# A change to a kernel

A Trainium2 kernel in raw Bass. Each change is traced through the code before it is run; then its result is given, and at the end why.

## The inputs

The reference program's inputs, by name, type and shape:

~~~text
L0_attn_x: float32 [32, 512, 256]
L0_attn_dn_g: float32 [256]
L0_attn_dn_b: float32 [256]
L0_attn_gates_w: float32 [256, 768]
L0_attn_gates_b: float32 [768]
L0_attn_lr_w: float32 [256, 1]
L0_attn_lr_b: float32 [1]
L0_attn_out_w: float32 [256, 256]
L0_attn_out_b: float32 [256]
L0_attn_mn_g: float32 [256]
L0_attn_mn_b: float32 [256]
L0_attn_w1: float32 [256, 256]
L0_attn_b1: float32 [256]
L0_attn_w2: float32 [256, 256]
L0_attn_b2: float32 [256]
L0_ffn_w_gate: int32 [768, 256]
L0_ffn_w_up: int32 [768, 256]
L0_ffn_w_down: int32 [256, 768]
~~~

## The kernel

This version passes the check below. Parts that the changes do not touch are left out, as marked.

~~~python
from contextlib import ExitStack
import concourse.bass as bass
from concourse import mybir
ALU = mybir.AluOpType
ACT = mybir.ActivationFunctionType
F32 = mybir.dt.float32
F32R = mybir.dt.float32r
I32 = mybir.dt.int32
P = 128
EPS = 1e-5
QUANT = 1.0 / 127.0
SUB = 32
A0, A1, A2, S0, FG, FU, FO0, FO1 = range(8)
# ... lines 14 to 17 left out
def delta_block_kernel(nc, x, dn_g, dn_b, gates_w, gates_b, lr_w, lr_b, out_w, out_b, mn_g, mn_b,
# ... lines 19 to 21 left out
    TB, CB, HB = T // P, C // P, H // P
    LOWER = TB * (TB - 1) // 2
    OFF = LOWER * P
    GCOL = {(1, 0): 0, (2, 0): P, (2, 1): 2 * P, (3, 0): 3 * P, (3, 1): 4 * P, (3, 2): 5 * P}
    GW = OFF + TB * P
    S_S, S_B, S_R1, S_SH, S_LR = range(5)
    NSUB = T // SUB
    GROUP = P // NSUB
    SLOTS = NS // GROUP
    QPB = P // SUB
    assert TB == 4 and CB == 2 and NS % GROUP == 0 and NS >= 3
    xhT_d = nc.dram_tensor("xhT_scratch", [NS, P, 2 * CB * T], F32, kind="Internal").ap()
    gg_d = nc.dram_tensor("gg_scratch", [NS, P, GW], F32, kind="Internal").ap()
    low_d = nc.dram_tensor("low_scratch", [NS * NSUB, SUB * SUB], F32, kind="Internal").ap()
    inv_d = nc.dram_tensor("inv_scratch", [NS * NSUB, SUB * SUB], F32, kind="Internal").ap()
    invT_d = nc.dram_tensor("invT_scratch", [NS * NSUB, SUB * SUB], F32, kind="Internal").ap()
    x_v = x.rearrange("n (j p) c -> n p j c", p=P)
    out_v = out.rearrange("n (j p) c -> n p j c", p=P)
    low_v = low_d.rearrange("(n j a) (r c) -> n a r j c", j=TB, a=QPB, c=SUB)
    inv_v = inv_d.rearrange("(n j a) (r c) -> n a r j c", j=TB, a=QPB, c=SUB)
    invT_v = invT_d.rearrange("(n j a) (r c) -> n a r j c", j=TB, a=QPB, c=SUB)
    low_slot = low_d.rearrange("(s l) e -> s l e", l=P)
    inv_slot = inv_d.rearrange("(s l) e -> s l e", l=P)
    invT_slot = invT_d.rearrange("(s l) e -> s l e", l=P)
    INV_STEPS = 2 + 2 * (SUB - 1)
    with ExitStack() as ctx:
        def sb(name, shape, dt=F32, c=ctx):
            return c.enter_context(nc.sbuf_tensor(name, shape, dt))
        held = []
        def sem(name):
            held.append(nc.alloc_semaphore(name=name))
            return held[-1]
        def sems(name, n):
            return [sem(f"{name}{k}") for k in range(n)]
        def end_program():
            nc.clear_and_free_semaphores(held)
            held.clear()
            nc.all_engine_barrier()
        ps = ctx.enter_context(nc.psum_tensor("ps", [P, 8, 512], F32))
        ident = sb("ident", [P, P])
        upper = sb("upper", [P, P])
        eps4 = sb("eps4", [P, TB])
        mhalf4 = sb("mhalf4", [P, TB])
        zero4 = sb("zero4", [P, TB])
        one4 = sb("one4", [P, TB])
        b1f = sb("b1f", [P, CB])
        def pair(name, shape, c=ctx):
            return sb(name + "_hi", shape, F32R, c=c), sb(name + "_lo", shape, F32R, c=c)
        wqk2 = pair("wqk", [P, CB, C])
        wvo2 = pair("wvo", [P, CB, C])
        w12 = pair("w1", [P, CB, C])
        w22 = pair("w2", [P, CB, C])
        bo_bc = sb("bo_bc", [P, C])
        b2_bc = sb("b2_bc", [P, C])
        wgT = sb("wgT", [P, CB, H], F32R)
        wuT = sb("wuT", [P, CB, H], F32R)
        wdT = sb("wdT", [P, HB, C], F32R)
        xt = sb("xt", [P, TB, C])
        xh = sb("xh", [P, TB, C])
        xhT = sb("xhT", [P, 2, CB, T], F32R)
        xhT2 = xhT[:, 0, :, :], xhT[:, 1, :, :]
        gg = sb("gg", [P, GW])
        xinv = sb("xinv", [P, TB, P])
        xT32 = sb("xT32", [P, TB, P])
# ... lines 86 to 103 left out
        def lows_stored(eng, n):
            for q in range(2):
                eng.wait_ge(low_out[q], 16 * QPB * ((n + 1 - q) // 2))
# ... lines 107 to 109 left out
        def split_matmul(pe, dst, a2, a_at, b2, b_at, start, stop, before=None, **kw):
# ... lines 111 to 122 left out
        def invert_step(eng, lanes, m, q):
            low, inv, tmp, low_in, zeroed_, dinv, scaled_, prod, subd = lanes
            low3 = low[:, :].rearrange("p (r c) -> p r c", c=SUB)
            inv3 = inv[:, :].rearrange("p (r c) -> p r c", c=SUB)
            inv_diag = inv[:, 0:SUB * SUB:SUB + 1]
            if q == 0:
                eng.wait_ge(zeroed_, m + 1)
                eng.wait_ge(low_in, 16 * (m + 1))
                eng.reciprocal(inv_diag, low[:, 0:SUB * SUB:SUB + 1]).then_inc(dinv, 1)
                return
            if q == 1:
                eng.wait_ge(dinv, m + 1)
                eng.tensor_tensor(low3, low3, inv_diag.unsqueeze(2).broadcast_to([P, SUB, SUB]), ALU.mult).then_inc(scaled_, 1)
                return
            j, half = (q - 2) // 2, q % 2
            n, w = SUB - 1 - j, j + 1
            t3 = tmp[:, 0:n * w].rearrange("p (r c) -> p r c", c=w)
            if half == 0:
                if j == 0:
                    eng.wait_ge(scaled_, m + 1)
                wait(eng, subd, m * (SUB - 1) + j)
                eng.tensor_tensor(t3, low3[:, j + 1:SUB, j:j + 1].broadcast_to([P, n, w]),
                                  inv3[:, j:j + 1, 0:w].broadcast_to([P, n, w]), ALU.mult).then_inc(prod, 1)
            else:
                eng.wait_ge(prod, m * (SUB - 1) + j + 1)
                eng.tensor_tensor(inv3[:, j + 1:SUB, 0:w], inv3[:, j + 1:SUB, 0:w], t3,
                                  ALU.subtract).then_inc(subd, 1)
        def invert_flip(eng, lanes, m, done):
            low, inv, subd = lanes[0], lanes[1], lanes[-1]
            eng.wait_ge(subd, (SUB - 1) * (m + 1))
            eng.tensor_copy(low[:, :].rearrange("p (r c) -> p r c", c=SUB),
                            inv[:, :].rearrange("p (r c) -> p c r", c=SUB)).then_inc(done, 1)
        def lane_sems(tag):
            return tuple(sem(what + tag) for what in ("low_in", "inv_zero", "dinv", "low_scaled", "prod", "subd"))
        def load_diag(sp, n, done):
            diag = bass.AP(tensor=gg_d.tensor, offset=gg_d[n].offset + OFF, ap=[[GW + 1, P], [P, TB], [1, 1]])
            with nc.allow_non_contiguous_dma(reason="one diagonal"):
                sp.dma_start(dg[:, :].unsqueeze(2), diag).then_inc(done, 16)
        def key_scales(pool, n, loaded_, n_loaded, made, count):
# ... lines 162 to 166 left out
            pool.tensor_tensor(r, dg[:, :], ri, ALU.mult).then_inc(made[1], 1)
            pool.tensor_tensor(l_, scal[:, n, S_LR, :], ri, ALU.mult)
            pool.wait_ge(made[1], count)
            pool.tensor_tensor(s_, scal[:, n, S_S, :], r, ALU.mult)
            pool.tensor_tensor(b_, scal[:, n, S_B, :], r, ALU.mult).then_inc(made[2], 1)
        def keep_busy(pe, bank, count):
            for _ in range(count):
                pe.matmul(ps[:, bank, 0:P], ones[:, :], ones[:, :], start=True, stop=True)
# ... lines 175 to 177 left out
        def row(v):
            return v.rearrange("(a c) -> a c", a=1)
        dcol = sb("dcol", [P, 2, CB])
        with ExitStack() as pre:
            KW = C + 2
            wall = sb("wallk", [P, CB, KW], c=pre)
            brow = sb("browk", [1, 2], c=pre)
            diff = sb("diff", [P, CB], c=pre)
            diff_bc = sb("diff_bc", [P, CB, P], c=pre)
            wg = sb("wgk", [P, CB, C], c=pre)
            kcol = sb("kcol", [P, CB], c=pre)
            kbias = sb("kbias", [P, 2, CB], c=pre)
            spare = sb("spare", [P, TB], c=pre)
            lrow = sb("lrow", [P, 2], c=pre)
            wlr = sb("wlr", [P, CB, 2], c=pre)
            wkT = sb("wkT", [P, CB, C], c=pre)
            s2 = pair("s", [P, CB, C], c=pre)
            pT = [sb(f"pT{q}", [P, 2, CB, 2 + T], F32R, c=pre) for q in range(2)]
            pT2 = [(t[:, 0, :, :], t[:, 1, :, :]) for t in pT]
            pT0 = [sb(f"pT0{q}", [P, CB, 2 + P], c=pre) for q in range(2)]
            pads, loaded = sem("pads"), sem("loaded")
            ones_set, zeroed, minus = sem("ones_set"), sem("zeroed"), sem("minus")
            diff_done, diff_bc_done = sem("diff_done"), sem("diff_bc_done")
            wg_done, kcol_ps, kcol_done = sem("wg_done"), sem("kcol_ps"), sem("kcol_done")
            kbias_done = sem("kbias_done")
            lrow_ps, lrow_done, wlr_done = sem("lrow_ps"), sem("lrow_done"), sem("wlr_done")
            wkT_ps, wkT_ev, s_ps, s_hi, s_lo = sem("wkT_ps"), sem("wkT_ev"), sem("s_ps"), sem("s_hi"), sem("s_lo")
            lr_hi, lr_lo = sem("lr_hi"), sem("lr_lo")
            id_done, x32_zero = sem("id_done"), sem("x32_zero")
            T0, P0, G0 = 0, 2, 4
            def setup_sp(sp):
                load_x(sp, 0)
                with nc.allow_non_contiguous_dma(reason="a few columns, once"):
                    sp.dma_start(wall[:, :, 0:C], gates_v[:, :, C:2 * C]).then_inc(loaded, 16)
                    sp.dma_start(dcol[:, 0, :], col(dn_g)).then_inc(loaded, 16)
                    sp.dma_start(dcol[:, 1, :], col(dn_b)).then_inc(loaded, 16)
                    sp.dma_start(kbias[:, 0, :], col(gates_b)[:, CB:2 * CB]).then_inc(loaded, 16)
                    sp.wait_ge(pads, 2)
                    sp.dma_start(wall[:, :, C:C + 1], lr_w.rearrange("(k p) o -> p k o", p=P)).then_inc(loaded, 16)
                    sp.dma_start(brow[:, 0:1], row(lr_b)).then_inc(loaded, 16)
            def setup_pool(pool):
                pool.memset(wall[:, :, C:KW], 0.0).then_inc(pads, 1)
                pool.memset(brow[:, :], 0.0).then_inc(pads, 1)
                pool.memset(ones[:, :], 1.0).then_inc(ones_set, 1)
                pool.wait_ge(ones_set, 1)
                pool.affine_select(out=ident[:, :], in_=ones[:, :], compare_op=ALU.is_equal, fill=0.0,
                                   base=0, pattern=[[-1, P]], channel_multiplier=1).then_inc(id_done, 1)
                pool.memset(upper[:, :], 0.0).then_inc(zeroed, 1)
                pool.wait_ge(zeroed, 1)
                for a in range(QPB - 1):
                    pool.memset(upper[a * SUB:(a + 1) * SUB, (a + 1) * SUB:P], -1.0).then_inc(minus, 1)
                pool.wait_ge(minus, QPB - 1)
                pool.memset(eps4[:, :], EPS)
                pool.memset(mhalf4[:, :], -0.5)
                pool.memset(zero4[:, :], 0.0)
                pool.memset(one4[:, :], 1.0)
                pool.memset(xinv[:, :, :], 0.0).then_inc(x32_zero, 1)
                pool.memset(xT32[:, :, :], 0.0).then_inc(x32_zero, 1)
                pool.wait_ge(x32_zero, 2)
                pool.wait_ge(id_done, 1)
            def setup_dve(dve):
                dve.wait_ge(ones_set, 1)
                dve.wait_ge(loaded, 6 * 16)
                dve.tensor_tensor(diff[:, :], dcol[:, 1, :], dcol[:, 0, :], ALU.subtract).then_inc(diff_done, 1)
                dve.wait_ge(diff_done, 1)
                for k in range(CB):
                    dve.tensor_scalar(diff_bc[:, k, :], ones[:, :], diff[:, k:k + 1], None,
                                      ALU.mult).then_inc(diff_bc_done, 1)
                for k in range(CB):
                    dve.tensor_scalar(wg[:, k, :], wall[:, k, 0:C], dcol[:, 0, k:k + 1], None, ALU.mult).then_inc(wg_done, 1)
                dve.tensor_scalar(kbias[:, 1, :], kbias[:, 0, :], 1.0 / C, None, ALU.mult).then_inc(kbias_done, 1)
            def setup_kcol(dve):
                dve.wait_ge(kbias_done, 1)
                dve.wait_ge(kcol_ps, 1)
                dve.scalar_tensor_tensor(out=kcol[:, :], in0=ps[:, P0, 0:CB], scalar=1.0 / C, in1=kbias[:, 1, :],
                                         op0=ALU.mult, op1=ALU.add).then_inc(kcol_done, 1)
            def setup_lr(dve):
                dve.wait_ge(lrow_ps, 1)
                dve.tensor_scalar(lrow[:, :], ps[:, P0 + 1, 0:2], 1.0 / C, None, ALU.mult).then_inc(lrow_done, 1)
                dve.wait_ge(lrow_done, 1)
                for k in range(CB):
                    dve.scalar_tensor_tensor(out=wlr[:, k, :], in0=wall[:, k, C:KW], scalar=dcol[:, 0, k:k + 1],
                                             in1=lrow[:, :], op0=ALU.mult, op1=ALU.add).then_inc(wlr_done, 1)
# ... lines 261 to 274 left out
            def setup_act(act):
                act.wait_ge(ones_set, 1)
# ... lines 277 to 285 left out
            def setup_pe(pe):
                pe.wait_ge(ones_set, 1)
                keep_busy(pe, G0 + 3, 14)
                pe.wait_ge(loaded, 6 * 16)
                pe.wait_ge(ones_set, 1)
# ... lines 291 to 326 left out
            pT_ps, pT_hi, pT_lo = sems("pT_ps", CB), sems("pT_hi", CB), sems("pT_lo", CB)
# ... lines 328 to 334 left out
            def store_gram(sp, n):
# ... lines 336 to 338 left out
                for a in range(QPB):
                    sp.dma_start(low_v[n][a], ggk[n % 2][a * SUB:(a + 1) * SUB, OFF:GW].rearrange("p (j c) -> p j c", c=P)
                                 [:, :, a * SUB:(a + 1) * SUB]).then_inc(low_out[n % 2], 16)
# ... lines 342 to 391 left out
            def stored(eng, n):
                wait(eng, gg_out[n % 2], 16 * (n // 2))
                wait(eng, low_out[n % 2], 16 * QPB * (n // 2))
            def act_g(act, n):
# ... lines 396 to 399 left out
                act.activation(scal[:, n, S_LR, 2:4].unsqueeze(2), grams[:, 2:4, 0:1], ACT.Copy).then_inc(g_act, 1)
            def dve_g(dve, n):
# ... lines 402 to 407 left out
                dve.tensor_copy(scal[:, n, S_LR, 0:2].unsqueeze(2), grams[:, 0:2, 0:1]).then_inc(g_dve, 1)
# ... lines 409 to 437 left out
            def act_pT(act, n):
                for k in range(CB):
                    act.wait_ge(pT_ps[k], n + 1)
# ... lines 441 to 466 left out
            def norms(pool, n):
# ... lines 468 to 471 left out
                pool.tensor_scalar(L[0], v, 1.0 + EPS, EPS * EPS, ALU.mult, ALU.add).then_inc(lstep[0], 1)
# ... lines 473 to 475 left out
                pool.tensor_tensor(L[1], s_, m, ALU.mult).then_inc(lstep[2], 1)
                pool.wait_ge(lstep[2], n + 1)
                pool.tensor_scalar(b_, L[1], -1.0, 1.0, ALU.mult, ALU.add).then_inc(ln_done, 1)
# ... lines 479 to 482 left out
                pool.tensor_tensor(L[3], m, r1, ALU.mult).then_inc(lstep[5], 1)
                pool.wait_ge(lstep[5], n + 1)
                pool.tensor_scalar(sh, L[3], -1.0, None, ALU.mult).then_inc(ln_rest, 1)
# ... lines 486 to 509 left out
            def pe_pT(pe, n):
                for m in range(CB):
                    wait(pe, pT_lo[m], n)
                    split_matmul(pe, ps[:, P0 + m, :], s2, [(slice(None), k, slice(m * P, (m + 1) * P)) for k in range(CB)],
                                 xhTk2[n % 3], [(slice(None), k, slice(None)) for k in range(CB)], True, True,
                                 before=None if m else lambda k: pe.wait_ge(xhT_lo[k], n + 1)).then_inc(pT_ps[m], 1)
            def pe_gram(pe, n):
                wait(pe, g_act, n)
                wait(pe, g_dve, n)
                def row(j, bank, at, c0, w, before=None):
                    return split_matmul(pe, ps[:, G0 + bank, at:at + w],
                                        xhTk2[n % 3], [(slice(None), k, slice(j * P, (j + 1) * P)) for k in range(CB)],
                                        pT2[n % 2], [(slice(None), k, slice(c0, c0 + w)) for k in range(CB)], True, True,
# ... lines 523 to 544 left out
            lanes0 = (sb("low0", [P, SUB * SUB], c=pre), sb("inv0", [P, SUB * SUB], c=pre),
                      sb("tmp0", [P, SUB // 2 * SUB // 2], c=pre)) + lane_sems("_first")
            inv_out, first_in, first_rho = sem("inv_out_first"), sem("first_in"), sems("first_rho", 3)
            FIRST = 2 * QPB + 4
# ... lines 549 to 608 left out
            def load_ints(sp, q):
# ... lines 610 to 612 left out
                else:
                    k, c0 = h % CB, h // CB * C
                    dst, src = wdi[:, k, c0:c0 + C], w_down[k * P:(k + 1) * P, c0:c0 + C]
                sp.dma_start(dst, src).then_inc(ints_in, 16)
            def load_first(sp):
# ... lines 618 to 625 left out
                for t, v in ((xinv, inv_v), (xT32, invT_v)):
                    for a in range(QPB):
                        sp.dma_start(t[a * SUB:(a + 1) * SUB, :, a * SUB:(a + 1) * SUB], v[0][a]).then_inc(first_in, 16)
# ... lines 629 to 635 left out
            def prep_dve(dve, q):
                if q == 0:
                    dve.wait_ge(bqv_done, 1)
                    dve.wait_ge(w_shift_ps, 1)
                    dve.scalar_tensor_tensor(out=qcol[:, :], in0=ps[:, T0 + 1, 0:QV // P], scalar=1.0 / C, in1=bqv[:, 1, :],
                                             op0=ALU.mult, op1=ALU.add).then_inc(w_shift_done, 1)
# ... lines 642 to 688 left out
            def prep_evicted(pe, q):
                if 0 <= q < SPLIT_AT:
                    done, count = ((w_shift_done, 1), (b1_sb, 1), (tq_done, 1), (tq_done, 2), (vo_done, 1), (qk_done, 1))[q]
                    pe.wait_ge(done, count)
            def prep_pe(pe, q):
# ... lines 694 to 708 left out
                if q in (2, 3):
                    pe.wait_ge(scaled, CB)
                    for m in range(CB):
                        for k in range(CB):
                            c0 = (q - 2) * C + m * P
                            mm = pe.transpose(piece(CB * m + k), wscaled[:, k, c0:c0 + P], ident[:, :])
# ... lines 715 to 739 left out
                    keys_pool(pool)
                    pool.wait_ge(b1_done, 1)
                @block.vector
                def _(dve):
                    keys_dve(dve)
                    dve.wait_ge(w_split_done, len(whole))
                    dve.wait_ge(ints_f, 3)
                @block.scalar
                def _(act):
                    setup_act(act)
                    keys_act(act)
                    act.wait_ge(bo_done, 1)
                @block.tensor
                def _(pe):
                    setup_pe(pe)
                    keys_pe(pe)
            end_program()
        with ExitStack() as mc:
            def mb(name, shape, dt=F32):
                return sb(name, shape, dt, c=mc)
            p1 = mb("p1", [P, TB, P])
            REST = P - SUB
            wt = mb("wt", [P, TB, C])
            xhm2 = pair("xhm", [P, TB, C], c=mc)
            gl2 = pair("gl", [P, OFF], c=mc)
            z2 = pair("z", [P, TB, C], c=mc)
            bt2 = pair("bt", [P, CB, C], c=mc)
            e2 = pair("e", [P, CB, C], c=mc)
            m2 = mb("m2", [P, CB, C])
            m22 = pair("m2", [P, CB, C], c=mc)
            a0 = mb("a0", [P, TB, C])
            bs2, mv2, ls2, sc2 = mb("bs2", [P, TB, 6]), mb("mv2", [P, TB, 2]), mb("ls2", [P, 2, TB]), mb("sc2", [P, 2, TB])
            bs3, mv3, ls3, sc3 = mb("bs3", [P, TB, 6]), mb("mv3", [P, TB, 2]), mb("ls3", [P, 1, TB]), mb("sc3", [P, 2, TB])
            xh2T2 = pair("xh2T", [P, CB, T], c=mc)
            h12 = pair("h1", [P, CB, T], c=mc)
            xa = mb("xa", [P, TB, C])
            xh3T2 = pair("xh3T", [P, CB, T], c=mc)
            x3h, x3l = xh3T2
            h1 = hf
            hh = mb("hh", [P, HB, T], F32R)
            hl = mb("hl", [P, HB, T], F32R)
            lanes = (mb("low", [P, SUB * SUB]), mb("inv", [P, SUB * SUB]), mb("tmp", [P, SUB // 2 * SUB // 2])) + lane_sems("")
            inv_out = sem("inv_out")
            INV_EACH = 10
            assert INV_EACH * (GROUP - 1) > INV_STEPS and SLOTS >= 3
            inv_in, gg_in, xhT_in, dg_in, xin, out_st = sem("inv_in"), sem("gg_in"), sem("xhT_in"), sem("dg_in"), sem("xin"), sem("out_st")
            rho_made = sems("rho_made", 3)
            p1_zero, flipped = sem("p1_zero"), sem("flipped")
            pT_ps, pT_ev, xa_ps, xa_ev, xb_ps, xb_ev = (sem("pT_ps"), sem("pT_ev"), sem("x_a_ps"), sem("x_a_ev"),
# ... lines 789 to 793 left out
            m2_ps, m2_sum, m2_hi, m2_ev = sem("m2_ps"), sem("m2_sum"), sem("m2_hi"), sem("m2_ev")
            xhm_hi, xhm_lo, gl_hi, gl_lo = sem("xhm_hi"), sem("xhm_lo"), sem("gl_hi"), sem("gl_lo")
            y_ps, a0_ev = sems("y_ps", 2), sems("a0_ev", TB)
# ... lines 797 to 806 left out
            sg_ev, hf_ev, hh_ev, hl_ev = sems("sg_ev", HB), sems("hf_ev", HB), sems("hh_ev", HB), sems("hl_ev", HB)
            fo_ps, ot_ev = sems("fo_ps", 2), sems("ot_ev", 2)
            wt_ps, wt_ev = sem("wt_ps"), sem("wt_ev")
            FFN_STEPS = 3 * HB * CB // 4
            FREE = (FG, FU, FO0, FO1)
            def diag(j):
                return gg[:, OFF + j * P:OFF + (j + 1) * P]
            def blk(j):
                return slice(j * P, (j + 1) * P)
            def after(eng, sem, n, each=1):
                wait(eng, sem, min(n, NS) * each)
            def overlapped(body):
                def run(eng):
                    for i in range(NS):
                        slot, r = (i // GROUP, i % GROUP) if i < NS - GROUP else (None, None)
                        body(eng, i, True, i >= 1, i >= 2, slot, r)
                    body(eng, NS, False, True, True, None, None)
                    body(eng, NS + 1, False, False, True, None, None)
# ... lines 825 to 830 stand in the diff
                def pe_transposes(pe, banks, src, done):
                    for k in range(CB):
# ... lines 833 to 842 stand in the diff
                        after(pe, m2_sum, i)
                    rows = slice(f * SUB, (f + 1) * SUB)
                    for j in range(TB):
                        mm = pe.matmul(ps[j * SUB:(j + 1) * SUB, row_bank(f), 0:f * SUB], p1[:, j, rows],
                                       xinv[:, j, 0:f * SUB], start=True, stop=True)
                        mm.then_inc((xa_ps, xb_ps, x128_ps)[f - 1], 1)
                def pe_zstep(pe, i, j):
                    pe.wait_ge(w_ev[j], i + 1)
                    if j < TB - 1:
                        pe.wait_ge(z_ev[j + 1], i + 1)
                    else:
                        pe.wait_ge(x128_ev, i + 1)
                    pe.matmul(ps[:, A1, 0:C], xinv[:, j, :], wt[:, j, :], start=True, stop=True).then_inc(z_ps[j], 1)
                def pe_wstep(pe, i, j):
                    pe.wait_ge(z_ev[j + 1], i + 1)
                    if j < TB - 2:
                        pe.wait_ge(w_ev[j + 1], i + 1)
                    if j == TB - 2:
# ... lines 861 to 863 left out
                    split_matmul(pe, ps[:, A0, 0:C], gl2, [(slice(None), slice(c, c + P)) for c in cols],
                                 z2, [(slice(None), m, slice(None)) for m in later], True, True).then_inc(w_ps[j], 1)
                def pe_bt(pe, i, j):
# ... lines 867 to 869 left out
                    for m in range(CB):
                        mm = split_matmul(pe, ps[:, A2, m * C:(m + 1) * C], xhm2, [(slice(None), j, blk(m))],
                                          z2, [(slice(None), j, slice(None))], j == TB - 1 and m == 0, j == 0,
# ... lines 873 to 875 left out
                def pe_square(pe, bank, lhs, rhs, done):
                    for m in range(CB):
                        mm = split_matmul(pe, ps[:, bank, m * C:(m + 1) * C], lhs, [(slice(None), k, blk(m)) for k in range(CB)],
                                          rhs, [(slice(None), k, slice(None)) for k in range(CB)], True, True)
                    mm.then_inc(done, 1)
                def pe_tokens(pe, bank, half, lhs, rhs, done, before=None):
                    for q in range(2):
                        mm = split_matmul(pe, ps[:, bank, q * C:(q + 1) * C],
                                          lhs, [(slice(None), k, blk(2 * half + q)) for k in range(CB)],
                                          rhs, [(slice(None), k, slice(None)) for k in range(CB)], True, True,
                                          before=None if q else before)
                    mm.then_inc(done, 1)
                def pe_mlp1(pe, i, m):
                    for k in range(CB):
                        if m == 0:
                            pe.wait_ge(t2_ev[k], i)
                        mm = split_matmul(pe, ps[:, (FU, S0)[m], :], w12, [(slice(None), k, blk(m))],
                                          xh2T2, [(slice(None), k, slice(None))], k == 0, k == CB - 1)
                    mm.then_inc(m1_ps[m], 1)
                def pe_gate_up(pe, i, h):
                    if h == 0:
                        after(pe, ot_ev[0], i - 1)
                    else:
                        pe.wait_ge(sg_ev[h - 1], i)
                    for w, bank, done in ((wgT, FG, gate_ps), (wuT, up_bank(h), up_ps)):
                        if bank != FG:
# ... lines 902 to 905 left out
                            else:
                                after(pe, ot_ev[1], i - 1)
                        for k in range(CB):
                            if h == 0 and bank == FG:
                                pe.wait_ge(x3h_ev[k], i)
                                pe.wait_ge(x3l_ev[k], i)
                            for part in (x3h, x3l):
                                mm = pe.matmul(ps[:, bank, :], w[:, k, blk(h)], part[:, k, :],
                                               start=(k == 0 and part is x3h), stop=(k == CB - 1 and part is x3l))
                        mm.then_inc(done, 1)
# ... lines 916 to 937 left out
                LAST = (A0, A1, FO0, FO1)
                def pe_last(pe, i):
                    for blocks in (range(HB - 1), (HB - 1,)):
                        for j in range(TB):
                            for h in blocks:
                                for part, made in ((hh, hh_ev), (hl, hl_ev)):
                                    if j == 0:
                                        pe.wait_ge(made[h], i - 1)
                                    mm = pe.matmul(ps[:, LAST[j], 0:C], part[:, h, blk(j)], wdT[:, h, :],
                                                   start=(h == 0 and part is hh), stop=(h == HB - 1 and part is hl))
                            if j % 2 and h == HB - 1:
                                mm.then_inc(fo_ps[j // 2], 1)
                def pe_body(pe, i, att, mlp, down, m, r):
                    if i == NS + 1:
                        pe_last(pe, i)
                        return
                    if i == 1:
                        pe.wait_ge(wt_ev, FFN_STEPS)
# ... lines 956 to 963 stand in the diff
                        pe_down(pe, i, 0, range(HB - 1))
                    if att and not down:
                        if i == 1:
                            keep_busy(pe, S0, 21)
                        pe_row_block(pe, i, 1)
                        pe_weights(pe, i, 1)
                        if i == 1:
                            keep_busy(pe, S0, 7)
                        pe_row_block(pe, i, 2)
                        pe_weights(pe, i, 2)
                        if i == 1:
                            keep_busy(pe, S0, 6)
                    if mlp:
                        pe.wait_ge(xh2_first, i)
                        pe.wait_ge(xh2_done, i)
                        pe.wait_ge(xh2_rest, i)
                        for k in range(CB):
                            after(pe, x3h_ev[k], i - 1)
                            after(pe, x3l_ev[k], i - 1)
# ... lines 983 to 993 left out
                    if mlp:
                        after(pe, hf_ev[HB - 2], i - 1)
# ... lines 996 to 998 left out
                    if mlp:
                        after(pe, hf_ev[HB - 1], i - 1)
# ... lines 1001 to 1006 left out
                    if down:
                        after(pe, h1_ev[0], i)
# ... lines 1009 to 1037 left out
                    if mlp:
                        if not att:
                            keep_busy(pe, A0, 18)
# ... lines 1041 to 1053 left out
                    if att:
                        pe.wait_ge(bt_ev, i + 1)
                        pe_square(pe, A0, bt2, wvo2, e_ps)
# ... lines 1057 to 1060 left out
                    if att:
                        pe.wait_ge(e_ev, i + 1)
                        pe_square(pe, A1, wqk2, e2, m2_ps)
# ... lines 1064 to 1068 left out
                    if att:
                        pe.wait_ge(m2_ev, i + 1)
                        wait(pe, xhT_in, 16 * i)
                        pe_tokens(pe, A0, 0, xhT2, m22, y_ps[0])
                        pe_tokens(pe, A2, 1, xhT2, m22, y_ps[1])
# ... lines 1074 to 1081 left out
                def act_silu(act, i, h):
# ... lines 1083 to 1085 left out
                    else:
                        after(act, hf_ev[HB - 2 + h], i - 1)
# ... lines 1088 to 1091 left out
                def act_z(act, i, j):
                    act.wait_ge(z_ps[j], i + 1)
                    act.activation(z2[0][:, j, :], ps[:, A1, 0:C], ACT.Copy).then_inc(z_hi[j], 1)
                def act_hi(act, dst, banks, src, done, n):
                    for k in range(CB):
                        act.wait_ge(src[k], n)
                        act.activation(dst[:, k, :], ps[:, banks[k], :], ACT.Copy).then_inc(done[k], 1)
                def act_relu(act, i, m, dst, done):
# ... lines 1100 to 1103 left out
                    act.activation(dst[:, m, :], ps[:, (FU, S0)[m], :], ACT.Relu, bias=b1f[:, m:m + 1]).then_inc(done[m], 1)
# ... lines 1105 to 1110 left out
                def act_body(act, i, att, mlp, down, m, r):
                    if i == 1:
                        act.wait_ge(wt_ps, FFN_STEPS)
                    if mlp:
                        for k in range(CB):
                            after(act, t3_ps[k], i - 1)
# ... lines 1117 to 1125 left out
                    if att:
                        wait(act, xin, i * 16)
                        wait(act, rho_made[2], i)
                        after(act, w_ev[0], i)
                        after(act, xhm_lo, i)
                        for j in (3, 0, 1, 2):
                            act.activation(xh[:, j, :], xt[:, j, :], ACT.Identity, scale=rs[:, i % 2, 0, j:j + 1],
                                           bias=rs[:, i % 2, 1, j:j + 1]).then_inc(xhm_done, 1)
                            if j == 3:
                                act.wait_ge(xhm_done, TB * i + 1)
                                after(act, z_ps[3], i)
# ... lines 1137 to 1148 left out
                    if att:
                        act.wait_ge(xhm_done, TB * (i + 1))
                        after(act, bt_ps, i)
# ... lines 1152 to 1170 left out
                    if att:
                        act.wait_ge(bt_ps, i + 1)
                        act.activation(flat(bt2[0]), ps[:, A2, :], ACT.Copy).then_inc(bt_hi, 1)
# ... lines 1174 to 1182 left out
                        act_hh(act, i, 0)
                    if att:
                        act.wait_ge(e_ps, i + 1)
                        act.activation(flat(e2[0]), ps[:, A0, :], ACT.Copy).then_inc(e_hi, 1)
                    if mlp:
                        act_silu(act, i, 1)
                        act_hh(act, i, 1)
                        act_silu(act, i, 2)
                    if att:
                        act.wait_ge(m2_sum, i + 1)
                        act.activation(m22[0][:, :, :], m2[:, :, :], ACT.Copy).then_inc(m2_hi, 1)
                    if mlp:
                        act_hh(act, i, 2)
                        act_silu(act, i, 3)
                        act_hh(act, i, 3)
                        act_silu(act, i, 4)
                        act_silu(act, i, 5)
                        act_hh(act, i, 4)
# ... lines 1201 to 1212 stand in the diff
                    rows = slice(f * SUB, (f + 1) * SUB)
                    for j in range(TB):
                        op = dve.tensor_copy(xinv[rows, j, 0:f * SUB], ps[j * SUB:(j + 1) * SUB, row_bank(f), 0:f * SUB])
                    op.then_inc(done, 1)
                def dve_w(dve, i, j):
                    dve.wait_ge(w_ps[j], i + 1)
                    dve.scalar_tensor_tensor(out=wt[:, j, :], in0=xh[:, j, :], scalar=rs[:, i % 2, 2, j:j + 1],
                                             in1=ps[:, A0, 0:C], op0=ALU.mult, op1=ALU.subtract).then_inc(w_ev[j], 1)
                def dve_stats(dve, n_done, bst_, mv_, bns, mvd):
                    for j in range(TB):
                        dve.wait_ge(bns[j], n_done)
                        agg = dve.bn_aggr(mv_[:, j, :], bst_[:, j, :])
                    agg.then_inc(mvd, 1)
                def dve_eps(dve, n_done, mv_, mvd, ls, done):
                    dve.wait_ge(mvd, n_done)
                    dve.tensor_scalar(ls[:, 0, :], mv_[:, :, 1], EPS, None, ALU.add).then_inc(done, 1)
                def dve_x2(dve, i, half, *rows):
                    dve.wait_ge(mo_ps[half], i)
                    if half == 0:
                        dve.wait_ge(xa_done, i)
                        after(dve, ln3_done, i - 1)
                    for j in rows or (2 * half, 2 * half + 1):
# ... lines 1235 to 1237 left out
                def dve_xh3(dve, i, blocks):
                    for j in blocks:
                        op = dve.tensor_scalar(xn[:, j, :], x2s[i % 2][:, j, :], mv3[:, j, 0:1], sc3[:, 0, j:j + 1],
                                               ALU.subtract, ALU.mult)
# ... lines 1242 to 1246 left out
                def dve_up(dve, i, h):
                    dve.wait_ge(up_ps, HB * i + (h + 1 - HB))
                    dve.wait_ge(sg_ev[h], i)
                    for made in (hh_ev, hl_ev):
                        if h >= 2:
                            dve.wait_ge(made[h - 2], i)
                        else:
                            after(dve, made[HB - 2 + h], i - 1)
                    dve.tensor_tensor(hf[:, h % 2, :], ps[:, up_bank(h), :], sg[:, h % 2, :], ALU.mult).then_inc(hf_ev[h], 1)
                def dve_rest(dve, lo, whole, hi, hi_done, n_done, done):
                    dve.wait_ge(hi_done, n_done)
                    dve.tensor_tensor(lo, whole, hi.bitcast(F32), ALU.subtract).then_inc(done, 1)
                def dve_hl(dve, i, h):
                    dve_rest(dve, hl[:, h, :], hf[:, h % 2, :], hh[:, h, :], hh_ev[h], i, hl_ev[h])
                def dve_z(dve, i, j):
                    dve_rest(dve, z2[1][:, j, :], ps[:, A1, 0:C], z2[0][:, j, :], z_hi[j], i + 1, z_ev[j])
# ... lines 1263 to 1265 left out
                def dve_lo(dve, lo, hi, banks, hi_done, done, n, which=range(CB)):
                    for k in which:
                        dve_rest(dve, lo[:, k, :], ps[:, banks[k], :], hi[:, k, :], hi_done[k], n, done[k])
                def dve_out(dve, i, half):
                    dve.wait_ge(fo_ps[half], i - 1)
                    if half == 0:
                        after(dve, out_st, i - 2, 16)
                    if i <= NS:
                        down = ps[:, (FG, FU)[half], :].rearrange("p (j c) -> p j c", c=C)
                    else:
                        down = ps[:, (A0, FO0)[half]:(A0, FO0)[half] + 2, 0:C]
                    dve.scalar_tensor_tensor(
                        out=ot[:, 2 * half:2 * half + 2, :], in0=down, scalar=QUANT * QUANT,
                        in1=x2s[(i - 1) % 2][:, 2 * half:2 * half + 2, :],
                        op0=ALU.mult, op1=ALU.add).then_inc(ot_ev[half], 1)
                def bank3(bank):
                    return ps[:, bank, :].rearrange("p (k c) -> p k c", c=C)
                def dve_invert(dve, m, r, first, end):
                    if r is not None:
                        for q in range(INV_EACH * r + first, min(INV_EACH * r + end, INV_STEPS + 1)):
                            if q < INV_STEPS:
                                invert_step(dve, lanes, m, q)
                            else:
                                invert_flip(dve, lanes, m, flipped)
                def dve_body(dve, i, att, mlp, down, m, r):
                    if mlp:
                        dve.wait_ge(l2[2], i)
                        for k in range(CB):
                            after(dve, t3_ps[k], i - 1)
# ... lines 1295 to 1301 stand in the diff
                        row_block(dve, i, 1)
                        if not down:
                            row_block(dve, i, 2)
                    if mlp:
                        dve_lo(dve, xh2T2[1], xh2T2[0], (FO0, FO1), t2_hi, t2_ev, i)
                    if att:
                        if down:
                            row_block(dve, i, 2)
                        wait(dve, gg_in, i * 16)
                        after(dve, w_ps[0], i)
                        dve.tensor_copy(gl2[0][:, :], gg[:, 0:OFF]).then_inc(gl_hi, 1)
                        row_block(dve, i, 3)
                    if mlp:
                        dve_h1_lo(dve, i, 0)
                    dve_invert(dve, m, r, 0, 1)
                    if att:
                        dve_z(dve, i, 3)
                    if mlp:
                        dve_h1_lo(dve, i, 1)
# ... lines 1321 to 1341 left out
                    if mlp:
                        dve.wait_ge(ln3_done, i)
                        after(dve, xh3_rest, i - 1)
                        dve.scalar_tensor_tensor(out=sc3[:, 1, :], in0=mv3[:, :, 0], scalar=-1.0, in1=sc3[:, 0, :],
                                                 op0=ALU.mult, op1=ALU.mult).then_inc(ln3_shift, 1)
# ... lines 1347 to 1362 left out
                    if att:
                        dve_rest(dve, bt2[1][:, :, :], bank3(A2), bt2[0][:, :, :], bt_hi, i + 1, bt_ev)
# ... lines 1365 to 1367 left out
                    if att:
                        dve_rest(dve, e2[1][:, :, :], bank3(A0), e2[0][:, :, :], e_hi, i + 1, e_ev)
# ... lines 1370 to 1372 left out
                    if att:
                        dve.wait_ge(m2_ps, i + 1)
                        dve.tensor_tensor(m2[:, :, :], bank3(A1), bo_bc[:, :].unsqueeze(1).broadcast_to([P, CB, C]),
                                          ALU.add).then_inc(m2_sum, 1)
# ... lines 1377 to 1383 left out
                    if att:
                        wait(dve, xin, i * 16)
                        after(dve, xa_done, i)
                        after(dve, ln2_done, i)
                        after(dve, xh2_rest, i)
                        for j in range(TB):
                            if j % 2 == 0:
                                dve.wait_ge(y_ps[j // 2], i + 1)
                            dve.scalar_tensor_tensor(out=a0[:, j, :], in0=xt[:, j, :], scalar=scal[:, i, S_R1, j:j + 1],
                                                     in1=ps[:, (A0, A2)[j // 2], (j % 2) * C:(j % 2 + 1) * C],
                                                     op0=ALU.mult, op1=ALU.add).then_inc(a0_ev[j], 1)
                        for j in range(TB):
                            dve.wait_ge(a0_ev[j], i + 1)
# ... lines 1397 to 1399 left out
                        dve.tensor_scalar(ls2[:, 1, :], mv2[:, :, 0], -1.0, None, ALU.mult).then_inc(l2[1], 1)
# ... lines 1401 to 1405 left out
                def _(dve):
                    dve.memset(p1[:, :, :], 0.0).then_inc(p1_zero, 1)
                    dve.wait_ge(p1_zero, 1)
                    overlapped(dve_body)(dve)
                def pool_rstd(pool, n_done, ls, eps_done, sc, done):
                    pool.wait_ge(eps_done, n_done)
                    pool.tensor_tensor(sc[:, 0, :], ls[:, 0, :], mhalf4[:, :], ALU.pow).then_inc(done, 1)
                def pool_body(pool, i, att, mlp, down, m, r):
                    if i == 1:
                        pool.wait_ge(wt_ps, FFN_STEPS)
                    if mlp:
# ... lines 1417 to 1419 left out
                        pool.tensor_tensor(sc2[:, 1, :], sc2[:, 0, :], ls2[:, 1, :], ALU.mult).then_inc(ln2_done, 1)
                        for k in range(CB):
                            after(pool, t3_ps[k], i - 1)
                        pool.wait_ge(ln2_done, i)
                        pool.tensor_scalar(xn[:, 0, :], a0[:, 0, :], sc2[:, 0, 0:1], sc2[:, 1, 0:1],
                                           ALU.mult, ALU.add).then_inc(xh2_done, 1)
# ... lines 1426 to 1428 left out
                    if mlp:
                        for j in range(TB):
                            after(pool, x2_ev[j], i - 1)
# ... lines 1432 to 1448 left out
                    if att:
                        wait(pool, xin, i * 16)
                        after(pool, xa_done, i)
                        if mlp:
                            pool.wait_ge(xh3_done, i)
                        pool.tensor_tensor(xa[:, :, :], xt[:, :, :], b2_bc[:, :].unsqueeze(1).broadcast_to([P, TB, C]),
                                           ALU.add).then_inc(xb_done, 1)
                    if att and i + 1 < NS:
                        after(pool, xhm_done, i, TB)
                        after(pool, w_ev[0], i)
                        key_scales(pool, i + 1, dg_in, 16 * (i + 1), rho_made, i + 1)
                    for h in range(HB - 2):
                        if mlp:
                            pool.wait_ge(hh_ev[h], i)
                            pool.tensor_tensor(hl[:, h, :], hf[:, h % 2, :], hh[:, h, :].bitcast(F32),
                                               ALU.subtract).then_inc(hl_ev[h], 1)
                @block.gpsimd
                def _(pool):
                    overlapped(pool_body)(pool)
                def load_inv(sp, n, dst, src):
                    for a in range(QPB):
                        sp.dma_start(dst[a * SUB:(a + 1) * SUB, :, a * SUB:(a + 1) * SUB], src[n][a]).then_inc(inv_in, 16)
                def load_blocks(sp, n):
                    sp.wait_ge(pT_ps, n)
                    wait(sp, inv_out, 32 * (n // GROUP))
                    load_inv(sp, n, xT32, invT_v)
                    if n > 1:
                        sp.wait_ge(rho_made[2], n - 1)
                    load_diag(sp, n, dg_in)
                    sp.wait_ge(gl_lo, n)
                    grams_stored(sp, n + 1)
                    sp.dma_start(gg[:, :], gg_d[n]).then_inc(gg_in, 16)
                    sp.wait_ge(z_ps[0], n)
                    load_inv(sp, n, xinv, inv_v)
                def load_rows(sp, n):
                    sp.wait_ge(a0_ev[TB - 1], n)
                    sp.wait_ge(xb_done, n)
                    sp.dma_start(xt[:, :, :], x_v[n]).then_inc(xin, 16)
                    sp.wait_ge(y_ps[1], n)
                    sp.dma_start(xhT[:, :, :, :].bitcast(F32).rearrange("p h k t -> p (h k t)"), xhT_d[n]).then_inc(xhT_in, 16)
                def store_out(sp, n):
                    sp.wait_ge(ot_ev[0], n + 1)
                    sp.wait_ge(ot_ev[1], n + 1)
                    sp.dma_start(out_v[n], ot[:, :, :]).then_inc(out_st, 16)
                def next_slot(sp, m, more):
# ... lines 1494 to 1539 left out
~~~

## The check

Each version is built for the chip and then run in the instruction-level simulator with its race detector on. The run must end, and the outputs must be finite and agree with the reference within bounds. A version can fail by a data race, a semaphore race, a deadlock, NaN or inf, wrong values, a read of memory that it has not written, or a refusal by the build. The simulator fills memory that was never written with NaN and refuses most reads of bytes that still belong to an earlier tile.

## Change 1, to the kernel above

~~~diff
--- before.py
+++ after.py
@@ -825,6 +825,10 @@
                 return run
             def up_bank(h):
                 return (FU, S0)[h % 2]
+            def sub(a):
+                return slice(a * SUB, (a + 1) * SUB)
+            def above_bank(b):
+                return (A0, A1, A2)[b - 1]
             def row_bank(f):
                 return (A1, A0, A1)[f - 1]
             with nc.Block() as block:
@@ -833,10 +837,14 @@
                         for j in range(TB):
                             mm = pe.transpose(ps[:, banks[k], blk(j)], src[:, j, blk(k)], ident[:, :])
                         mm.then_inc(done[k], 1)
-                def pe_level(pe, bank, lhs, rhs, c0, w, rows, done):
+                def pe_above(pe):
                     for j in range(TB):
-                        mm = pe.matmul(ps[rows, bank, j * w:(j + 1) * w], lhs(j)[:, rows], rhs[:, j, c0:c0 + w], start=True, stop=True)
-                    mm.then_inc(done, 1)
+                        for b in range(1, QPB):
+                            for a in range(b):
+                                mm = pe.matmul(ps[sub(a), above_bank(b), j * SUB:(j + 1) * SUB], diag(j)[sub(b), sub(a)],
+                                               xT32[sub(b), j, sub(b)], start=True, stop=True)
+                            if j == TB - 1:
+                                mm.then_inc(pT_ps, 1)
                 def pe_row_block(pe, i, f):
                     pe.wait_ge((pT_ev, xa_ev, xb_ev)[f - 1], i + 1)
                     if f == 1:
@@ -956,8 +964,9 @@
                     if att:
                         wait(pe, inv_in, i * 32 * QPB)
                         wait(pe, gg_in, i * 16)
-                        after(pe, a0_ev[1], i)
-                        pe_level(pe, A0, diag, xT32, SUB, REST, slice(0, REST), pT_ps)
+                        after(pe, a0_ev[TB - 1], i)
+                        after(pe, m2_sum, i)
+                        pe_above(pe)
                         pe_weights(pe, i, 0)
                     if down:
                         after(pe, sg_ev[HB - 1], i - 1)
@@ -1201,12 +1210,13 @@
                 @block.scalar
                 def _(act):
                     overlapped(act_body)(act)
-                def levels(bank, w, rows):
-                    return ps[rows, bank, 0:TB * w].rearrange("p (j c) -> p j c", c=w)
-                def masked(dve, i):
-                    dve.wait_ge(pT_ps, i + 1)
-                    dve.tensor_tensor(p1[0:REST, :, SUB:P], levels(A0, REST, slice(0, REST)),
-                                      upper[0:REST, SUB:P].unsqueeze(1).broadcast_to([REST, TB, REST]), ALU.mult).then_inc(pT_ev, 1)
+                def minus_above(dve, i):
+                    for b in range(1, QPB):
+                        dve.wait_ge(pT_ps, (QPB - 1) * (i + 1))
+                        op = dve.tensor_scalar(p1[0:b * SUB, :, sub(b)],
+                                               ps[0:b * SUB, above_bank(b), 0:TB * SUB].rearrange("p (j c) -> p j c", c=SUB),
+                                               -1.0, None, ALU.mult)
+                    op.then_inc(pT_ev, 1)
                 def row_block(dve, i, f):
                     src_ps, done = ((xa_ps, xa_ev), (xb_ps, xb_ev), (x128_ps, x128_ev))[f - 1]
                     dve.wait_ge(src_ps, TB * (i + 1))
@@ -1295,7 +1305,7 @@
                         dve.tensor_scalar(xn[:, 1, :], a0[:, 1, :], mv2[:, 1, 0:1], sc2[:, 0, 1:2],
                                           ALU.subtract, ALU.mult).then_inc(xh2_first, 1)
                     if att:
-                        masked(dve, i)
+                        minus_above(dve, i)
                     if down:
                         dve_hl(dve, i - 1, HB - 1)
                     if att:
~~~

### Trace

1. Hunks in order.
 - Helpers `sub(a)` (a 32-wide slice) and `above_bank(b)`, which gives A0, A1, A2 for b = 1, 2, 3.
 - `pe_level` becomes `pe_above`: 32-row, 32-column matmuls from `gg` and `xT32` into banks A0, A1, A2. `pT_ps` is incremented for each b when j is 3.
 - `pe_body`: the wait moves from `a0_ev[1]` to `a0_ev[TB - 1]`, `m2_sum` is added, and `pe_above` is called.
 - `masked` and `levels` become `minus_above`: three `tensor_scalar` ops from PSUM into `p1`, and one increment of `pT_ev`.
 - `dve_body` calls the new function.

2. Does the new product give the old values? `xinv` and `xT32` are zeroed by `pool.memset`, and the loads fill only `[a*SUB:(a+1)*SUB, :, a*SUB:(a+1)*SUB]`, so `xT32` is block diagonal. The old K=128 product at output block (a, b) was therefore the sum over the one row block b: diag[b, a] transposed, times xT32[b, b]. The new matmul forms exactly that. For b=3 it runs a=0, 1, 2, so rows 0:96 of bank A2 are written. For b=1 it is a=0, rows 0:32 of A0. The old mask `upper` held -1.0 at block columns above the diagonal, and the new scalar is -1.0. The blocks that are not written keep the zeros of `p1_zero`. The values agree.

3. Are the operand positions and shapes legal? Both inputs start at partition 32b, so the row tile is b; the output starts at 32a, so the column tile is a. Columns j*32 run up to 128 fp32, which is 512 bytes of a 2 KiB bank. The Trainium skill's PSUM page says two row tiles must not write one bank at once. Bank A0 is written only by row tile 1, A1 by tile 2 and A2 by tile 3. Different column tiles may share a bank. Each matmul has `start=True` and `stop=True` and accumulates nothing, so cleared bits cost nothing. The DVE ops read PSUM and write SBUF from partition 0, with 32, 64 and 96 rows and equal [rows, 4, 32] shapes. This closes.

4. Are A0, A1 and A2 free when iteration i starts? The last printed readers of iteration i-1 are these: `m2_sum` reads `bank3(A1)`, and the `a0` ops read A0 for j=0,1 and A2 for j=2,3. `after(pe, a0_ev[TB - 1], i)` covers A0 and A2, since the DVE issues and completes these in order and j=3 is the last reader. `after(pe, m2_sum, i)` covers A1. For i=0 the counts are zero and `end_program` has already put a barrier after the setup. The banks close for the printed users.

5. Does the DVE read before the products are finished? `pe_above` runs j=0..3 and increments only at j=3, once for each b, which is 3 per iteration. `minus_above` waits for `(QPB - 1) * (i + 1)`: 3 at i=0, 6 at i=1, 3·NS at the last. Every increment is from PE, whose matmuls complete in program order by the TensorE page. All three banks are therefore complete before the first read. `pe_row_block` at f=1 writes A1 after `pT_ev` reaches i+1, which the b=3 op raises last on the in-order DVE. No cycle arises: the matmuls wait only on the previous iteration's results and loads.

6. Who else waits on `pT_ps`? `load_blocks` holds `sp.wait_ge(pT_ps, n)`, followed by `load_inv(sp, n, xT32, invT_v)`. The diff leaves it alone. Before the change one increment came after all the reads of iteration n-1, so n meant that `xT32` was fully read. What does n mean now? After iteration k the count is 3(k+1).

7. The first trip is n=1. At i=0, j=3, the single b=1 matmul raises `pT_ps` to 1, and the SP wait is met. Still to come on PE are b=2 (two matmuls reading `xT32[64:96, 3, 64:96]`) and b=3 (three reading `xT32[96:128, 3, 96:128]`). The next SP line is `wait(sp, inv_out, 32 * (n // GROUP))`. NSUB is 512/32 = 16 and GROUP is 8, so this asks for 0. The DMAs of `load_inv` then write `xT32[a*SUB:(a+1)*SUB, :, a*SUB:(a+1)*SUB]` for a=0..3, including the very blocks at a=2 and a=3 that those matmuls read. Does another wait stand between? `rho_made[2]`, `gl_lo` and `z_ps[0]` come after this load in the function, and at n=1 the first of them is skipped. Nothing printed orders the five reads with the writes.

8. Is n=2 better? After iteration 0 the count is 3, so `wait_ge(pT_ps, 2)` is met with no matmul of iteration 1 done. SP has by then passed `z_ps[0] >= 1`, which belongs to iteration 0. The load for item 2 may overwrite item 1's `xT32` before `pe_above` of i=1 reads it. For a middle n=5 the previous iterations leave 12, and again the wait holds nothing. For n=NS-1 it is the same. Lines 1494 to 1539, with the SP order, are left out, but they cannot place a wait inside `load_blocks` between its `pT_ps` wait and the load. The n=1 hazard could be shut only by an earlier wait on something later than the whole of `pe_above`; no printed line has one.

9. What follows for `inv_in`? PE waits for `i * 32 * QPB`, which is 128 at i=1: 64 from `xT32` and 64 from `xinv` of item 1. If item 2's `xT32` load is already in flight, its completions can fill that count before `xinv` has landed. That is a possible semaphore race, but it is one iteration later than step 7 and depends on the unseen SP order.

10. `gg` needs its own check, since `diag(j)` is read by the same matmuls. Its reload waits for `gl_lo`, which follows `gl_hi`; that copy is issued on the DVE after `minus_above` of the same iteration. So `gg` is not overwritten while `pe_above` reads it. This one closes; only `xT32` lost its guard.

11. Weighing: the arithmetic, banks and DVE count hold. The unscaled SP wait lets the DMA write `xT32` unordered with the PE's reads already in the first iteration. Stale or mixed values, and the `inv_in` count, would come after. The forecast is that the race detector reports a data race on `xT32`.

Verdict before the run: it fails with a data race (chance of passing: 4 in 100).

### Result

The version failed with a data race.

~~~text
RaceCondition: Single-core race (core 0)
WRITE(xT32) without proper synchronization with prior op READ(xT32) which is PE instruction #1569, but this WRITE is only synchronized with PE instructions through #1567. The current op is SDMA packets on HWDGE queue of SP (qSPDynamicHW) engines 0,1,2,3,4,5,6,7,8,9,10,11,12,13,14,15 (#278 on engine 0).
Prior Instruction I-4910 :  PE Matmult out=[dt.float32@ps_set+131680:[[4096, 32], [1, 32]]] in=[dt.float32@xT32_set+33216:[[512, 32], [1, 32]], dt.float32@gg_set+83104:[[1280, 32], [1, 32]]] start_tensor_calc=True stop_tensor_calc=True tile_size=(32, 32) tile_position=(64, 32)  update:S[pT_ps]++1
Current Instruction I-26333 :  SP DMACopy out=[dt.float32@xT32_set+32832:[[512, 32], [128, 4], [1, 32]]] in=[dt.float32@invT_scratch_set+18432:[[32, 32], [4096, 4], [1, 32]]] queue=qSPDynamicHW mode=Copy oob_is_err=True cce_op=AluOpType.bypass single_packet=False ant_dge_precooked=True  update:S[inv_in]+=16
~~~

## Trying a fix

Step 7 found this. PE #1569, at `tile_position=(64, 32)`, is the b=2, a=1, j=3 read of `xT32`; the SP DMACopy writes item 1's a=2 block, ordered only through #1567, which fits the b=1 increment. The `load_blocks` wait must count `(QPB - 1) * n`.

~~~diff
--- before.py
+++ after.py
@@ -1480,5 +1480,5 @@
                         sp.dma_start(dst[a * SUB:(a + 1) * SUB, :, a * SUB:(a + 1) * SUB], src[n][a]).then_inc(inv_in, 16)
                 def load_blocks(sp, n):
-                    sp.wait_ge(pT_ps, n)
+                    sp.wait_ge(pT_ps, (QPB - 1) * n)
                     wait(sp, inv_out, 32 * (n // GROUP))
                     load_inv(sp, n, xT32, invT_v)
~~~

At n=1 the wait asks for 3, reached only by the last b=3 matmul, so all item 0 reads of `xT32` precede the load; later n scale alike, and `inv_in` regains its order. The count is reachable, so no new cycle arises. The remaining risks are a left-out wait on `pT_ps` and left-out users of A1 or A2, which are now written early in an iteration. Passing is likely. Chance of passing: 84 in 100.

The patched version passed the check.

The run confirms that `(QPB - 1) * n` in `load_blocks` is enough, and that no left-out wait on `pT_ps` or use of A1 or A2 fails the check; the patched version was not run on a chip. The patch cures the fault and keeps all of the change. One increment per iteration, after the last b=3 matmul of j=3, with the DVE wait at `i + 1` and the SP wait left at `n`, is another place to mend; it was not run.

## Why change 1 failed

The deciding rule is in the code: a wait that stands for all the reads of n iterations must ask for a count that is reached only once the last of those reads is done, here the increments per iteration times n, since the first increments of an iteration say nothing of the matmuls after them. Before the change, `pe_level` raised `pT_ps` once, after its last matmul, so n meant that all reads were done.

A chip is exposed too: the Trainium skill's DMA page says that a transfer is held only by the issuing sequencer's semaphore wait.

The trace in hindsight. The forecast was right, and step 7 decided it. It names the exact window: five reads of `xT32` are left when the wait is met.

Steps 7 to 9 touch left-out SP code. Step 8 passes over the printed waits of `load_rows` on `a0_ev[TB - 1]` and `y_ps[1]`, which come later than the whole of `pe_above` and would shut the window at n=1 if `load_rows(sp, 1)` ran first; the order of the calls is left out. The result settles that no earlier wait protects n=1; it does not show n=2 or the `inv_in` mix-up. The patched version rules out the latter by its code: at n=2 the wait asks for 6, which requires the matmuls of iteration 1, and those follow PE's `inv_in` wait for 128. Step 10 relies on left-out lines for how `gl_lo` follows `gl_hi`.

To carry over. When a change splits one producer's work so that its semaphore rises several times per iteration, recount every waiter on that semaphore, including the DMA queue that reuses the source buffer, not only the consumer edited in the same diff.
